# A change to a kernel

A Trainium2 kernel in raw Bass. Each change is traced through the code before it is run; then its result is given, and at the end why.

## The inputs

From the reference program:

~~~python
kernel_name = 'mk_flamingo_gated_d1_seqx_r4_45ca6b'
~~~

The reference program's inputs, by name, type and shape:

~~~text
x: float32 [4, 512, 512]
ctx_512: float32 [4, 64, 128]
g_xattn: float32 [1]
g_ffn: float32 [1]
L0_xattn_Wq: float32 [2048, 512]
L0_xattn_w_kc_q: float32 [16, 128, 384]
L0_xattn_w_kc_kv: float32 [16, 128, 128]
L0_xattn_W_qr: float32 [16, 384, 64]
L0_xattn_W_kr: float32 [16, 128, 64]
L0_xattn_Wo: float32 [512, 2048]
L0_ffn_wq_gate: int32 [1408, 512]
L0_ffn_s_gate: float32 [1408]
L0_ffn_wq_up: int32 [1408, 512]
L0_ffn_s_up: float32 [1408]
L0_ffn_wq_down: int32 [512, 1408]
L0_ffn_s_down: float32 [512]
~~~

## The kernel

This version passes the check below. Parts that the changes do not touch are left out, as marked.

~~~python
import concourse.bass as bass
from concourse import mybir
from contextlib import ExitStack
FP32 = mybir.dt.float32
FP16 = mybir.dt.float16
INT32 = mybir.dt.int32
ALU = mybir.AluOpType
ACT = mybir.ActivationFunctionType
AX = mybir.AxisListType
RMAX = bass.bass_isa.ReduceOp.max
P = 128
B, S, D = 4, 512, 512
H, L = 16, 64
DK = 128
DC = 128
CQ = 384
R = 64
HID = 1408
DCH = D // P
QCH = CQ // P
JCH = HID // P
TPB = S // P
NT = B * TPB
PAIRS = H // 2
BL = B * L
# ... lines 26 to 45 left out
def gated_block(nc, x_d, ctx_d, ctx_swapped_d, cos_d, sin_d, gx_d, gf_d, wq_d, wkcq_d, wkckv_d,
                wqr_d, wkr_d, wo_d, wffn_d, sg_d, su_d, sd_d, out_d):
    ctx = ExitStack()
    with ctx:
        def sb(name, shape, dt):
            return ctx.enter_context(nc.sbuf_tensor(name, shape, dt))
        def sem(name):
            return ctx.enter_context(nc.semaphore(name))
# ... lines 54 to 59 left out
        down_row = sb("down_row", [P, D], FP32)
# ... lines 61 to 102 left out
        wo = v32[:, H * D:2 * H * D].rearrange("p (h n) -> p h n", h=H)
        t2 = work[:, 0:H * BL]
        ex = [work[:, i * HL:(i + 1) * HL] for i in range(2)]
        x2t = work[:, 2048:4096].bitcast(FP16).rearrange("p (s c t) -> p s c t", s=2, c=DCH)
        u_t = work[:, 4096:8192]
        pt = work[:, 4096:6144].bitcast(FP16).rearrange("p (i s q t) -> p i s q t", i=2, s=2, q=PAIRS)
        xn = [work[:, 6144 + i * D:6144 + (i + 1) * D] for i in range(2)]
        xt = work[:, 7168:8192].bitcast(FP16).rearrange("p (i s c t) -> p i s c t", i=2, s=2, c=DCH)
        sil = [work[:, 4096 + i * S:4096 + (i + 1) * S] for i in range(2)]
        hid = [work[:, 5120 + i * S:5120 + (i + 1) * S] for i in range(2)]
        o_sb = [work[:, 6144 + i * D:6144 + (i + 1) * D] for i in range(TPB)]
        junk = g_region[:, 2 * at_end:2 * at_end + 4 * D]
        a1t = g32[:, at_end + 2 * D:at_end + 2 * D + PAIRS * DK].rearrange("p (q k) -> p q k", q=PAIRS)
        krt = spare[:, :].rearrange("p (q n) -> p q n", q=PAIRS)
        xn2 = [spare[:, i * D:(i + 1) * D] for i in range(TPB)]
        def w_hi(m, r):
            return g_region[:, bass.ds(r * B * HL + m * HL, piece_width(r))]
        def staged(r):
            return work[:, 2048 + r % 2 * PIECE:2048 + r % 2 * PIECE + piece_width(r)].bitcast(INT32)
        def staged_again(r):
            at_r = (PPW + r % 2) * B * HL
# ... lines 124 to 126 left out
        def columns(part, m, at_w, width):
            return part(m, at_w // PIECE)[:, at_w % PIECE:at_w % PIECE + width]
        at = PIECES * PIECE
        h_all = v_region[:, at:at + 2 * JCH * S].rearrange("p (s j t) -> p s j t", s=2, j=JCH)
        at += 2 * JCH * S
        w_tmp = v_region[:, at:at + 2 * PIECE].bitcast(FP32)
        def piece_source(m, r):
            return wffn_d[:, bass.ds(m, 1), r * PIECE:r * PIECE + piece_width(r)].rearrange("p a n -> p (a n)")
        psum = ctx.enter_context(nc.psum_tensor("psum", [P, 4096], FP32))
        def slot(n):
            return psum[:, ((n + 3) % 4) * 1024:((n + 3) % 4 + 1) * 1024]
        def scores_ps(i):
            return psum[:, (i % 2) * HL:(i % 2 + 1) * HL]
# ... lines 140 to 145 stand in the diff
            return psum[:, 1024 + (j % 2) * 512:1024 + (j % 2) * 512 + S]
        def bank(i):
            return psum[:, i * 512:(i + 1) * 512]
        def x2t_ps(i):
# ... lines 150 to 155 stand in the diff
            i = names.index(name)
            return sc[:, i:i + 1]
        w_scale = sc[:, 20:23]
        w_inv = sc[:, 23:26]
# ... lines 160 to 168 left out
        x_loaded = [None] + [sem(f"x_loaded{g}") for g in range(1, B)]
        params_loaded = sem("params_loaded")
        piece_loaded = [sem(f"piece_loaded{k}") for k in range(2)]
        out_stored = [sem(f"out_stored{k}") for k in range(TPB)]
# ... lines 173 to 208 left out
        xn_ready = sem("xn_ready")
        xt_filled = sem("xt_filled")
        xt_hi_ready = sem("xt_hi_ready")
# ... lines 212 to 236 left out
        xn2_ready = sem("xn2_ready")
# ... lines 238 to 242 left out
        silu_ready = sem("silu_ready")
        hidden_ready = sem("hidden_ready")
        h_hi_ready = sem("h_hi_ready")
        h_lo_ready = sem("h_lo_ready")
# ... lines 247 to 252 stand in the diff
        def slot_of(stage, n):
            return slot(order.index(f"{stage}{n}"))
        def v_part(s, v):
            return v_all[:, v // 2, s, v % 2 * 2:v % 2 * 2 + 2].rearrange("p b n -> p (b n)")
# ... lines 257 to 260 left out
        def x_tile(t):
            return x_res[:, bass.ds(t, 1), :].rearrange("p a n -> p (a n)")
        block = ctx.enter_context(nc.Block())
        @block.sync
        def _(sp):
            sp.dma_start(ctx_t, ctx_d).then_inc(ctx_loaded, 16)
            sp.dma_start(cos_t, cos_d).then_inc(ctx_loaded, 16)
            for q in range(2):
                half = slice(q * H * R // 2, (q + 1) * H * R // 2)
                sp.dma_start(wkr[:, half], wkr_d[:, half]).then_inc(wkr_loaded[q], 16)
            sp.dma_start(wkckv, wkckv_d).then_inc(wkckv_loaded, 16)
            def load_keys(g):
                sp.dma_start(wqr[:, 4 * g:4 * g + 4], wqr_d[:, 4 * g:4 * g + 4]).then_inc(keys_loaded[g], 16)
                sp.dma_start(wkcq[:, 4 * g:4 * g + 4], wkcq_d[:, 4 * g:4 * g + 4]).then_inc(keys_loaded[g], 16)
            load_keys(0)
            load_keys(1)
            for g, (h0, h1) in enumerate(WO_PARTS):
                sp.dma_start(wo[:, h0:h1], wo_d[:, h0:h1]).then_inc(wo_loaded[g], 16)
            load_keys(2)
            load_keys(3)
            sp.dma_start(gx[:, :], gx_d.partition_broadcast(P)).then_inc(params_loaded, 16)
            sp.dma_start(gf[:, :], gf_d.partition_broadcast(P)).then_inc(params_loaded, 16)
            sp.dma_start(sg[:, :], sg_d).then_inc(params_loaded, 16)
            sp.dma_start(su[:, :], su_d).then_inc(params_loaded, 16)
            sp.dma_start(down_row[:, :], sd_d.partition_broadcast(P)).then_inc(params_loaded, 16)
            for g in range(4):
                sp.dma_start(wq[:, 4 * g:4 * g + 4], wq_d[:, 4 * g:4 * g + 4]).then_inc(wq_loaded[g], 16)
            sp.wait_ge(g_scales_ready, 1)
            for t in range(TPB):
                sp.wait_ge(g_filled, t + 1)
                sp.dma_start(x_tile(t), x_d[:, t, :]).then_inc(first_x_loaded[t], 16)
            for g in range(1, B):
                sp.wait_ge(g_filled, 4 * g + 4)
                sp.dma_start(x_res[:, TPB * g:TPB * g + TPB], x_d[:, TPB * g:TPB * g + TPB]).then_inc(x_loaded[g], 16)
            def load_piece(m, r, wait=True):
                if wait:
                    sp.wait_ge(piece_cast, m * PPW + r - 1)
                    sp.wait_ge(piece_maxed, m * PPW + r - 1)
                sp.dma_start(staged(r), piece_source(m, r)).then_inc(piece_loaded[r % 2], 16)
            load_piece(0, 0, wait=False)
            load_piece(0, 1, wait=False)
            with sp.Fori(0, 2) as m:
# ... lines 303 to 308 left out
            sp.wait_ge(big_ready, 1)
            again = sp.value_load(big[0:1, 0:1], min_val=0, max_val=1)
            with sp.If(again != 0):
                for m in range(3):
                    for r in range(PPW):
                        n = m * PPW + r
# ... lines 315 to 327 stand in the diff
            nc.gpsimd.memset(less_zero[:, :], -ZERO_POINT).then_inc(pool_constants, 1)
            pool.wait_ge(pool_constants, 2)
            nc.gpsimd.affine_select(out=ident[:, :], in_=ident[:, :], compare_op=ALU.not_equal, fill=1.0,
# ... lines 331 to 335 left out
            def probabilities(i, m):
                pool.wait_ge(row_inv_ready, i + 1)
                nc.gpsimd.tensor_tensor(by_head(ex[m]), by_head(ex[m]),
                                        row_inv[:, m, :].unsqueeze(2).to_broadcast([P, H, L]), ALU.mult) \
                    .then_inc(probs_ready, 1)
            for n, inverted, ready in ((0, half_inv_ready, half_probs_ready), (1, row_inv_ready, probs_ready)):
                pool.wait_ge(inverted, 1)
                half = ex_half(n).rearrange("p (h l) -> p h l", h=H // 2)
                nc.gpsimd.tensor_tensor(half, half, row_inv[:, 0, n * H // 2:(n + 1) * H // 2].unsqueeze(2)
                                        .to_broadcast([P, H // 2, L]), ALU.mult).then_inc(ready, 1)
            for k in range(1, TPB):
                probabilities(k, k % 2)
            with pool.Fori(1, B) as g:
# ... lines 349 to 354 left out
            with pool.If(again != 0):
                pool.wait_ge(attn_ready, NT)
                pool.wait_ge(ffn_scales_ready, 1)
                pool.wait_ge(piece_cast, PIECES)
                for n in range(PIECES):
# ... lines 360 to 364 left out
                    nc.gpsimd.tensor_scalar(w_tmp[:, 0:w], staged_again(r), -ZERO_POINT, w_scale[:, m:m + 1],
                                            ALU.add, ALU.mult).then_inc(tmp_ready, 1)
                    pool.wait_ge(tmp_ready, n + 1)
                    nc.gpsimd.tensor_copy(w_hi(m, r), w_tmp[:, 0:w]).then_inc(piece_scaled, 1)
# ... lines 369 to 378 stand in the diff
            act.dma_start(sin_t, sin_d).then_inc(ctx_loaded, 16)
            squared = [0]
            def squares_of(w, loaded, parts, g):
                h0, h1 = parts[g]
# ... lines 383 to 385 left out
                nc.scalar.activation(junk[:, 0:(h1 - h0) * D], w[:, h0:h1, :].rearrange("p h n -> p (h n)"),
# ... lines 387 to 389 left out
            for k in range(2):
                act.wait_ge(kr_filled, k + 1)
                nc.scalar.activation(krt[:, 4 * k:4 * k + 4, :].rearrange("p q n -> p (q n)"), slot_of("kr", k),
                                     ACT.Copy).then_inc(kr_copied, 1)
            for k in range(4):
# ... lines 395 to 398 left out
                nc.scalar.activation(u_t[:, k * 1024:(k + 1) * 1024], slot_of("u", k), ACT.Copy) \
                    .then_inc(u_copied, 1)
            def copy_t2(k):
                act.wait_ge(t2_filled, k + 1)
                nc.scalar.activation(t2[:, k * 1024:(k + 1) * 1024], slot_of("t2_", k), ACT.Copy).then_inc(t2_copied, 1)
            def first_part_of_v(v):
                act.wait_ge(v_filled, v + 1)
                nc.scalar.activation(v_part(0, v), slot_of("v", v), ACT.Copy, scale=s1("v_up")).then_inc(v_hi_ready, 1)
# ... lines 407 to 421 left out
            act.wait_ge(params_loaded, 80)
            nc.scalar.activation(s1("tanh_x"), gx[:, :], ACT.Tanh).then_inc(tanh_ready, 1)
            nc.scalar.activation(s1("tanh_f"), gf[:, :], ACT.Tanh).then_inc(tanh_ready, 1)
# ... lines 425 to 430 stand in the diff
                nc.scalar.activation(g_all[:, 0, :, :, h * L:(h + 1) * L].rearrange("p c b l -> p (c b) l"),
                                     slot_of("g", h).rearrange("p (m l) -> p m l", l=L),
                                     ACT.Copy, scale=s1("g_up")).then_inc(g_hi_ready, 1)
                if h == H - 4:
                    act.wait_ge(ln_ready, 1)
# ... lines 436 to 449 stand in the diff
                    act.wait_ge(pt_filled, i)
                    nc.scalar.activation(pt[:, (k + 1) % 2, 0].rearrange("p q t -> p (q t)"), pt_ps, ACT.Copy,
                                         scale=P_SCALE).then_inc(pt_hi_ready, 1)
                if scores and (not isinstance(i, int) or i >= 2):
                    if k == 2 and ln_count is not None:
                        act.wait_ge(ln_ready, ln_count)
                    normalise(xn[k % 2], (i + 2) % NT).then_inc(xn_ready, 1)
                if scores:
                    if isinstance(i, int) and i == 0:
                        for n, shifted, ready in ((0, half_shifted_ready, half_exp_ready),
                                                  (1, shifted_ready, exp_ready)):
                            act.wait_ge(shifted, 1)
                            nc.scalar.activation(ex_half(n), ex_half(n), ACT.Exp, scale=s1("exp_scale")) \
                                .then_inc(ready, 1)
                    else:
                        act.wait_ge(shifted_ready, i + 1)
                        nc.scalar.activation(ex[k % 2], ex[k % 2], ACT.Exp, scale=s1("exp_scale")) \
                            .then_inc(exp_ready, 1)
# ... lines 468 to 473 left out
            for k in range(TPB):
                attention_period(k, k, True, k >= 1, 2)
            act.wait_ge(pool_constants, 2)
            with act.Fori(1, B - 1) as g:
                for k in range(TPB):
                    attention_period(g * TPB + k, k, True, True, g + 2)
                    cast_pieces(g - 1, k)
            for k in range(TPB):
                attention_period((B - 1) * TPB + k, k, True, True)
                cast_pieces(B - 2, k)
                normalise(xn2[k], k).then_inc(xn2_ready, 1)
            def first_parts_of_x2t(b, ps):
                for i in range(TPB):
                    act.wait_ge(x2t_filled, b * TPB + i + 1)
# ... lines 488 to 511 stand in the diff
            def by_batch(a):
                return a.rearrange("p (b l) -> p b l", b=B)
            nc.vector.tensor_tensor(by_batch(kvt[:, :]), by_batch(ctx_t),
                                    cos_t.unsqueeze(1).to_broadcast([P, B, L]), ALU.mult).then_inc(rope_step, 1)
            nc.vector.tensor_tensor(by_batch(ctx_s), by_batch(ctx_s),
                                    sin_t.unsqueeze(1).to_broadcast([P, B, L]), ALU.mult).then_inc(rope_step, 1)
            dve.wait_ge(rope_step, 2)
            nc.vector.tensor_tensor(kvt[:, :], kvt[:, :], ctx_s, ALU.add).then_inc(kv_ready, 1)
# ... lines 520 to 533 left out
            def sum_of_parts(k, k0, k1):
                dve.wait_ge(squares_ready, k1)
                nc.vector.tensor_reduce(tens_max[:, k:k + 1], part_sum[:, k0:k1], AX.X, ALU.add) \
                    .then_inc(tensor_max, 1)
            def fold_bound(first):
                step(nc.vector.tensor_scalar(s1("t0"), all_max[:, first:first + 1], all_max[:, first:first + 1],
                                             float(DK) ** 2, ALU.mult, ALU.mult))
            def fold_scales(first, up, ready):
                squares, t0, t1 = all_max[:, first + 1:first + 2], s1("t0"), s1("t1")
                step(nc.vector.tensor_scalar(t0, t0, squares, TINY, ALU.mult, ALU.max))
                step(nc.vector.tensor_scalar(t1.bitcast(INT32), t0.bitcast(INT32), 1, None, ALU.logical_shift_right))
                step(nc.vector.tensor_scalar(t1.bitcast(INT32), t1.bitcast(INT32), -1.0, float(0x5F3759DF),
                                             ALU.mult, ALU.add))
                nc.vector.tensor_scalar(s1(up), t1, 0.9 * TOP, None, ALU.mult).then_inc(ready, 1)
                dve.wait_ge(ready, 1)
# ... lines 549 to 599 left out
            step(nc.vector.tensor_tensor(s1("attn_gain"), s1("tanh_x"), s1("v_down"), ALU.mult))
            NEWTONS = 3
            LN_STEPS = 3 + 4 * NEWTONS + 1
            def normalisation(call, sets, scale, bias, stages=range(NEWTONS + 2)):
# ... lines 604 to 606 left out
                for stage in stages:
                    done = [0 if stage == 0 else 3 + 4 * (stage - 1)]
                    def after(instruction):
                        instruction.then_inc(ln_step, 1)
                        done[0] += 1
                        dve.wait_ge(ln_step, call * LN_STEPS + done[0])
                    if stage == 0:
                        after(nc.vector.tensor_scalar(v, var, EPS, None, ALU.add))
                        after(nc.vector.tensor_scalar(y.bitcast(INT32), v.bitcast(INT32), 1, None,
                                                      ALU.logical_shift_right))
                        after(nc.vector.tensor_scalar(y.bitcast(INT32), y.bitcast(INT32), -1.0, float(0x5F3759DF),
                                                      ALU.mult, ALU.add))
                    elif stage <= NEWTONS:
                        after(nc.vector.tensor_tensor(c, y, y, ALU.mult))
                        after(nc.vector.tensor_tensor(c, c, v, ALU.mult))
                        after(nc.vector.tensor_scalar(c, c, -0.5, 1.5, ALU.mult, ALU.add))
                        after(nc.vector.tensor_tensor(y, y, c, ALU.mult))
                    else:
                        after(nc.vector.tensor_scalar(scale, y, X_SCALE, None, ALU.mult))
                        nc.vector.scalar_tensor_tensor(out=bias, in0=mean, scalar=-1.0, in1=scale,
                                                       op0=ALU.mult, op1=ALU.mult).then_inc(ln_ready, 1)
            def of_batch(a, b):
                return a[:, bass.ds(b * TPB, TPB)].unsqueeze(1)
            def of_batches(a, b):
                return a[:, bass.ds(b * TPB, 3 * TPB)].rearrange("p (s t) -> p s t", s=3)[:, 0:3:2, :]
            def hold():
                dve.wait_ge(params_loaded, 80)
            def x_statistics(t, m, done, count):
                nc.vector.bn_stats(x_stats[:, m, :], x_tile(t)).then_inc(done, 1)
                hold()
                dve.wait_ge(done, count)
                nc.vector.bn_aggr(meanvar[:, 1, m, :], x_stats[:, m, :]).then_inc(meanvar_ready, 1)
            def first_normalisation(stages):
# ... lines 640 to 646 stand in the diff
                dve.wait_ge(g_hi_ready, h + 1)
                nc.vector.scalar_tensor_tensor(
                    out=g_all[:, 1, :, :, h * L:(h + 1) * L].rearrange("p c b l -> p (c b) l"),
                    in0=slot_of("g", h).rearrange("p (m l) -> p m l", l=L), scalar=s1("g_up"),
                    in1=g_all[:, 0, :, :, h * L:(h + 1) * L].rearrange("p c b l -> p (c b) l"),
                    op0=ALU.mult, op1=ALU.subtract).then_inc(g_lo_ready, 1)
# ... lines 653 to 664 left out
            def first_tile():
                hh = H // 2
                for n, scores, maxed, shifted in (
                        (0, half_scores_ready, half_max_ready, half_shifted_ready),
                        (1, scores_ready, row_max_ready, shifted_ready)):
                    half = scores_ps(0)[:, n * 512:(n + 1) * 512].rearrange("p (h l) -> p h l", h=hh)
                    rows = row_max[:, 0, n * hh:(n + 1) * hh]
                    dve.wait_ge(scores, 1)
                    nc.vector.tensor_reduce(rows, half, AX.X, ALU.max).then_inc(maxed, 1)
                    dve.wait_ge(maxed, 1)
                    nc.vector.tensor_tensor(ex_half(n).rearrange("p (h l) -> p h l", h=hh), half,
                                            rows.unsqueeze(2).to_broadcast([P, hh, L]), ALU.subtract) \
                        .then_inc(shifted, 1)
                for n, exped, summed, inverted in ((0, half_exp_ready, half_sum_ready, half_inv_ready),
                                                   (1, exp_ready, row_sum_ready, row_inv_ready)):
                    rows = slice(n * hh, (n + 1) * hh)
                    dve.wait_ge(exped, 1)
                    nc.vector.tensor_reduce(row_sum[:, 0, rows], ex_half(n).rearrange("p (h l) -> p h l", h=hh),
                                            AX.X, ALU.add).then_inc(summed, 1)
                    dve.wait_ge(summed, 1)
                    nc.vector.reciprocal(row_inv[:, 0, rows], row_sum[:, 0, rows]).then_inc(inverted, 1)
            def attention_period(i, k, scores, probs, attn):
                m = k % 2
                if scores:
                    second_part_of_rows(i + 1, k + 1)
                if scores and isinstance(i, int) and i == 0:
                    first_tile()
                    return
                if scores:
                    dve.wait_ge(scores_ready, i + 1)
                    nc.vector.tensor_reduce(row_max[:, m, :], by_head(scores_ps(k)), AX.X, ALU.max) \
                        .then_inc(row_max_ready, 1)
                    dve.wait_ge(row_max_ready, i + 1)
                    nc.vector.tensor_tensor(by_head(ex[m]), by_head(scores_ps(k)),
                                            row_max[:, m, :].unsqueeze(2).to_broadcast([P, H, L]),
                                            ALU.subtract).then_inc(shifted_ready, 1)
                if probs:
                    dve.wait_ge(pt_hi_ready, i)
                    nc.vector.scalar_tensor_tensor(out=pt[:, (k + 1) % 2, 1].rearrange("p q t -> p (q t)"),
                                                   in0=pt_ps, scalar=P_SCALE,
                                                   in1=pt[:, (k + 1) % 2, 0].rearrange("p q t -> p (q t)"),
                                                   op0=ALU.mult, op1=ALU.subtract).then_inc(pt_lo_ready, 1)
                if scores:
                    dve.wait_ge(exp_ready, i + 1)
                    nc.vector.tensor_reduce(row_sum[:, m, :], by_head(ex[m]), AX.X, ALU.add) \
                        .then_inc(row_sum_ready, 1)
                    dve.wait_ge(row_sum_ready, i + 1)
                    nc.vector.reciprocal(row_inv[:, m, :], row_sum[:, m, :]).then_inc(row_inv_ready, 1)
                if attn:
                    dve.wait_ge(attn_ready, i - 1)
                    nc.vector.scalar_tensor_tensor(out=x_tile(i - 2), in0=out_ps, scalar=s1("attn_gain"),
                                                   in1=x_tile(i - 2), op0=ALU.mult, op1=ALU.add) \
                        .then_inc(x1_ready, 1)
                    hold()
                    dve.wait_ge(x1_ready, i - 1)
                    nc.vector.bn_stats(x1_stats[:, (k + 2) % TPB, :], x_tile(i - 2)).then_inc(x1_stats_ready, 1)
                    hold()
                    dve.wait_ge(x1_stats_ready, i - 1)
                    nc.vector.bn_aggr(meanvar[:, 0, (k + 2) % TPB, :], x1_stats[:, (k + 2) % TPB, :]) \
                        .then_inc(x1_meanvar_ready, 1)
            def maxima_of_pieces(m, k):
                for r in PIECES_OF_PERIOD[k]:
                    dve.wait_ge(piece_loaded[r % 2], m * (16 * PPW // 2) + 16 * (r // 2 + 1))
                    nc.vector.tensor_reduce(ffn_max[:, bass.ds(m * PPW + r, 1)], staged(r), AX.X, ALU.max,
                                            apply_absolute_value=True).then_inc(piece_maxed, 1)
            def next_statistics(g, k):
                if k < 2:
                    for m in (2 * k, 2 * k + 1):
                        if isinstance(g, int):
# ... lines 734 to 736 left out
            for k in range(TPB):
                attention_period(k, k, True, k >= 1, k >= 2)
# ... lines 739 to 741 left out
                if k == 1:
                    dve.wait_ge(meanvar_ready, 2 * TPB)
                    normalisation(1, slice(1, 2), of_batch(ln_scale, 1), of_batch(ln_bias, 1))
            for g in range(2, B):
                dve.wait_ge(x_loaded[g], 16)
            with dve.Fori(1, B - 1) as g:
                for k in range(TPB):
                    attention_period(g * TPB + k, k, True, True, True)
                    next_statistics(g, k)
                    if k == 1:
                        dve.wait_ge(x1_meanvar_ready, g * TPB)
                        dve.wait_ge(meanvar_ready, g * TPB + 2 * TPB)
                        normalisation(g + 1, slice(0, 2), of_batches(ln_scale, g - 1), of_batches(ln_bias, g - 1))
                    maxima_of_pieces(g - 1, k)
            for k in range(TPB):
                attention_period((B - 1) * TPB + k, k, True, True, True)
                if k == 1:
                    dve.wait_ge(x1_meanvar_ready, (B - 1) * TPB)
                    normalisation(B, slice(0, 1), of_batch(ln_scale, B - 2), of_batch(ln_bias, B - 2))
                maxima_of_pieces(B - 2, k)
            def second_parts_of_x2t(b, ps):
                for i in range(TPB):
                    dve.wait_ge(x2t_hi_ready, b * TPB + i + 1)
                    nc.vector.tensor_tensor(x2t[:, 1, :, i * P:(i + 1) * P],
# ... lines 766 to 773 stand in the diff
            dve.wait_ge(piece_maxed, PIECES)
            nc.vector.tensor_reduce(tens_max[:, 4:7], ffn_max[:, :].rearrange("p (m n) -> p m n", m=3),
                                    AX.X, ALU.max).then_inc(tensor_max, 1)
# ... lines 777 to 780 left out
            step(nc.vector.tensor_scalar(w_bound, all_max[:, 4:7], ZERO_POINT, None, ALU.add))
            step(nc.vector.reciprocal(w_scale, w_bound))
            step(nc.vector.tensor_scalar(w_scale, w_scale, EXACT, 1.0, ALU.mult, ALU.subtract))
            step(nc.vector.tensor_tensor(w_scale, w_scale, w_big, ALU.mult))
            step(nc.vector.tensor_scalar(w_scale, w_scale, 1.0, None, ALU.add))
            step(nc.vector.reciprocal(w_inv, w_scale))
            step(nc.vector.tensor_tensor(s1("t0"), w_bound[:, 0:1], w_bound[:, 1:2], ALU.mult))
            step(nc.vector.tensor_tensor(s1("t0"), s1("t0"), all_max[:, 7:8], ALU.mult))
            step(nc.vector.tensor_scalar(s1("h_bound"), s1("t0"), float(D) * D, TINY, ALU.mult, ALU.max))
            step(nc.vector.reciprocal(s1("t1"), s1("h_bound")))
            step(nc.vector.tensor_scalar(s1("gate_k"), w_inv[:, 0:1], 1.0 / X_SCALE, None, ALU.mult))
            step(nc.vector.tensor_scalar(s1("up_k"), w_inv[:, 1:2], s1("t1"), TOP / X_SCALE, ALU.mult, ALU.mult))
            step(nc.vector.tensor_scalar(s1("down_k"), w_inv[:, 2:3], s1("h_bound"), 1.0 / TOP, ALU.mult, ALU.mult))
            step(nc.vector.tensor_tensor(s1("down_k"), s1("down_k"), s1("tanh_f"), ALU.mult))
            step(nc.vector.tensor_scalar(sg[:, :], sg[:, :], s1("gate_k"), None, ALU.mult))
            step(nc.vector.tensor_scalar(su[:, :], su[:, :], s1("up_k"), None, ALU.mult))
            nc.vector.tensor_scalar(down_row[:, :], down_row[:, :], s1("down_k"), None, ALU.mult) \
                .then_inc(ffn_scales_ready, 1)
            attention_period(NT + 1, 1, False, False, True)
            dve.wait_ge(x1_meanvar_ready, NT)
            normalisation(B + 1, slice(0, 1), of_batch(ln_scale, B - 1), of_batch(ln_bias, B - 1))
# ... lines 802 to 808 stand in the diff
                    nc.vector.scalar_tensor_tensor(out=hid[j % 2], in0=up_ps(j), scalar=su[:, j:j + 1],
                                                   in1=sil[j % 2], op0=ALU.mult, op1=ALU.mult) \
                        .then_inc(hidden_ready, 1)
# ... lines 812 to 822 stand in the diff
            for _ in range(WARM_UPS):
                nc.tensor.transpose(pt_ps[:, 0:P], ident[:, :], ident[:, :])
            pe.wait_ge(kv_ready, 1)
            for q in range(PAIRS):
                if q % 4 == 0:
                    pe.wait_ge(wkr_loaded[q // 4], 16)
                last = nc.tensor.matmul(slot_of("kr", q // 4)[:, q % 4 * BL:(q % 4 + 1) * BL], wkr[:, q * P:(q + 1) * P], kvt[:, :],
                                        start=True, stop=True)
                if q % 4 == 3:
                    last.then_inc(kr_filled, 1)
            def make_u(k):
                for h in range(4 * k, 4 * k + 4):
                    last = nc.tensor.matmul(slot_of("u", k)[:, (h % 4) * BL:(h % 4 + 1) * BL],
                                            wkckv[:, h * DK:(h + 1) * DK], kvt[:, :], start=True, stop=True)
                last.then_inc(u_filled, 1)
            def make_a1(k):
                for q in range(4 * k, 4 * k + 4):
                    if q % 2 == 0:
                        pe.wait_ge(keys_loaded[q // 2], 32)
                    for c in range(QCH):
                        for h in (2 * q, 2 * q + 1):
                            half = (h % 2) * R
                            last = nc.tensor.matmul(slot_of("a1_", k)[half:half + R, q % 4 * DK:(q % 4 + 1) * DK],
                                                    wqr[:, h, c, :], wkcq[:, h, c, :],
                                                    start=c == 0, stop=c == QCH - 1)
                last.then_inc(a1_filled, 1)
            def make_t2(k):
                for h in range(4 * k, 4 * k + 4):
                    half = (h % 2) * R
                    at_h = (t2_at(h) % 4) * BL
                    last = nc.tensor.matmul(slot_of("t2_", k)[:, at_h:at_h + BL], a1t[half:half + R, h // 2, :],
                                            krt[half:half + R, h // 2, :], start=True, stop=True)
                last.then_inc(t2_filled, 1)
            def make_v(v):
# ... lines 857 to 859 left out
                for m in range(2):
                    b = v % 2 * 2 + m
                    for h in (2 * q, 2 * q + 1):
                        half = (h % 2) * L
                        at_u = h * BL + b * L
                        last = nc.tensor.matmul(slot_of("v", v)[half:half + L, m * D:(m + 1) * D],
                                                u_t[:, at_u:at_u + L], wo[:, h, :], start=True, stop=True)
                last.then_inc(v_filled, 1)
# ... lines 868 to 904 left out
            def transpose_rows(dst, src):
                for c in range(DCH):
                    last = nc.tensor.transpose(dst[:, c * P:(c + 1) * P], src[:, c * P:(c + 1) * P], ident[:, :])
# ... lines 908 to 916 stand in the diff
                    pe.wait_ge(v_lo_ready, 2 * PAIRS - 3 + h)
                else:
                    pe.wait_ge(g_lo_ready, h - 3)
                for c in range(DCH):
                    last = nc.tensor.matmul(slot_of("g", h)[:, c * BL:(c + 1) * BL], wq[:, h, c * P:(c + 1) * P],
                                            t2[:, t2_at(h) * BL:(t2_at(h) + 1) * BL], start=True, stop=True)
                last.then_inc(g_filled, 1)
            def g_at(s, c, b, n):
                return g_region[:, bass.ds((s * DCH + c) * B * HL + b * HL + n * 512, 512)]
            def v_at(q, s, b):
                return v_region[:, bass.ds((q * 2 + s) * B * D + b * D, D)]
# ... lines 928 to 936 stand in the diff
                        pe.wait_ge(g_lo_ready, H - 2)
                        for n in range(HL // 512):
                            if n == 1:
                                last.then_inc(half_scores_ready, 1)
                                pe.wait_ge(g_lo_ready, H)
                            for c in range(DCH):
                                for sx, sy in ((0, 0), (0, 1), (1, 0)):
                                    last = nc.tensor.matmul(scores_ps(k)[:, n * 512:(n + 1) * 512],
                                                            xt[:, m, sx, c, :], g_at(sy, c, b, n),
                                                            start=c == 0 and sx + sy == 0,
                                                            stop=c == DCH - 1 and sx == 1)
                    else:
                        for c in range(DCH):
                            for sx, sy in ((0, 0), (0, 1), (1, 0)):
                                for n in range(HL // 512):
                                    last = nc.tensor.matmul(scores_ps(k)[:, n * 512:(n + 1) * 512],
                                                            xt[:, m, sx, c, :], g_at(sy, c, b, n),
                                                            start=c == 0 and sx + sy == 0,
                                                            stop=c == DCH - 1 and sx == 1)
                    last.then_inc(scores_ready, 1)
                if probs:
                    if isinstance(i, int) and i == 1:
                        pe.wait_ge(half_probs_ready, 1)
                    pe.wait_ge(probs_ready, i)
                    if not isinstance(i, int) or i >= 2:
                        pe.wait_ge(pt_lo_ready, i - 1)
                    for q in range(PAIRS):
                        last = nc.tensor.transpose(pt_ps[:, q * P:(q + 1) * P],
                                                   ex[(k + 1) % 2][:, q * P:(q + 1) * P], ident[:, :])
                    last.then_inc(pt_filled, 1)
                if attn:
                    pe.wait_ge(pt_lo_ready, i - 1)
                    if not isinstance(i, int) or i >= 3:
                        pe.wait_ge(x1_ready, i - 2)
                    bb = b if k % TPB >= 2 else b - 1
                    for q in range(PAIRS):
                        for sx, sy in ((0, 0), (0, 1), (1, 0)):
                            last = nc.tensor.matmul(out_ps, pt[:, k % 2, sx, q, :], v_at(q, sy, bb),
                                                    start=q == 0 and sx + sy == 0,
                                                    stop=q == PAIRS - 1 and sx == 1)
                    last.then_inc(attn_ready, 1)
            for k in range(TPB):
                attention_period(k, k, 0, True, k >= 1, k >= 2)
            with pe.Fori(1, B) as g:
                for k in range(TPB):
                    attention_period(g * TPB + k, k, g, True, True, True)
            def transpose_batch(b, ps):
                for i in range(TPB):
# ... lines 985 to 991 stand in the diff
                                                     (1, up_ps(j), up_filled, hidden_ready)):
                            if j >= 2:
# ... lines 994 to 1019 stand in the diff
            attention_period(NT + 1, 1, B, False, False, True)
            pe.wait_ge(pt_lo_ready, NT)
            pe.wait_ge(xt_lo_ready, NT + 1)
            pe.wait_ge(piece_cast, PIECES)
# ... lines 1024 to 1030 left out
def kernel(x, ctx_512, g_xattn, g_ffn, L0_xattn_Wq, L0_xattn_w_kc_q, L0_xattn_w_kc_kv, L0_xattn_W_qr,
# ... lines 1032 to 1046 left out
    laid = [
        ("x", a["x"].reshape(NT, P, D).transpose(1, 0, 2)),
# ... lines 1049 to 1054 left out
        ("wq", a["wq"].reshape(H, DK, D).transpose(1, 0, 2)),
# ... lines 1056 to 1059 left out
        ("wo", a["wo"].T.reshape(H, DK, D).transpose(1, 0, 2)),
        ("wffn", np.stack([a["wg"].T.reshape(DCH, P, HID).transpose(1, 0, 2).reshape(P, W_COLS),
# ... lines 1062 to 1078 left out
~~~

## The check

Each version is built for the chip and then run in the instruction-level simulator with its race detector on. The run must end, and the outputs must be finite and agree with the reference within bounds. A version can fail by a data race, a semaphore race, a deadlock, NaN or inf, wrong values, a read of memory that it has not written, or a refusal by the build. The simulator fills memory that was never written with NaN and refuses most reads of bytes that still belong to an earlier tile. The race detector takes semaphore waits and drains, with what follows from them, as order. Queue order serves between TensorE's matmuls and transposes, except in the row-tile case below; on another engine it does not order a compute instruction's write after an earlier compute instruction's read, whatever the distance. It also counts as data races, when nothing orders them, two engines on one PSUM bank and 32-partition quadrant, reads included; two matmuls from different row tiles of one tiling mode into one bank and quadrant; and two Pool instructions in which different Q7 cores both read or both write the same 16 partitions, the cores being counted from each operand's start partition. A wait on an engine's compute instruction covers its earlier compute instructions. Most reads of SBUF or PSUM bytes last written under another tensor's name are refused, padding included.

## Change 1, to the kernel above

~~~diff
--- before.py
+++ after.py
@@ -140,6 +140,8 @@
         pt_ps = psum[:, 2048:3072]
         out_ps = psum[:, 3072:3584]
         xt_ps = psum[:, 3584:4096]
+        def rows_ps(t):
+            return out_ps if isinstance(t, int) and t == 1 else xt_ps
         def gate_ps(j):
             return psum[:, (j % 2) * 512:(j % 2) * 512 + S]
         def up_ps(j):
@@ -150,6 +152,8 @@
             return bank((4, 5, (JCH - 2) % 2, 2 + (JCH - 2) % 2)[i])
         def down_ps(i):
             return psum[:, 3072 + (i % 2) * 512:3072 + (i % 2) * 512 + D]
+        def last_ps(n):
+            return (bank(0), down_ps(TPB - 1))[n]
         names = ["g_up", "exp_scale", "v_up", "v_down", "tanh_x", "tanh_f",
                  "attn_gain", "t0", "t1", "h_bound", "h_up", "gate_k", "up_k", "down_k"]
         def s1(name):
@@ -247,6 +251,9 @@
         down_filled = sem("down_filled")
         down_scaled = sem("down_scaled")
         out_ready = sem("out_ready")
+        half_down_filled = sem("half_down_filled")
+        half_down_scaled = sem("half_down_scaled")
+        half_out_ready = sem("half_out_ready")
         order = ["kr0", "kr1", "u0", "u1", "u2", "a1_0", "u3", "t2_0", "t2_1"]
         order += [f"v{v}" for v in range(PAIRS - 1)] + ["a1_1", f"v{PAIRS - 1}", "t2_2", "t2_3"]
         order += [f"v{v}" for v in range(PAIRS, 2 * PAIRS)] + [f"g{h}" for h in range(H)]
@@ -315,13 +322,21 @@
                         if n >= 2:
                             sp.wait_ge(piece_split, n - 1)
                         sp.dma_start(staged_again(r), piece_source(m, r)).then_inc(piece_loaded[r % 2], 16)
-            with sp.Fori(0, B) as b:
+            def store(b, i):
+                sp.wait_ge(out_ready, b * TPB + i + 1)
+                sp.dma_start(out_d[:, bass.ds(b * TPB + i, 1), :], o_sb[i].rearrange("p (a n) -> p a n", a=1)) \
+                    .then_inc(out_stored[i], 16)
+            with sp.Fori(0, B - 1) as b:
                 for i in range(TPB):
-                    sp.wait_ge(out_ready, b * TPB + i + 1)
-                    sp.dma_start(out_d[:, bass.ds(b * TPB + i, 1), :], o_sb[i].rearrange("p (a n) -> p a n", a=1)) \
-                        .then_inc(out_stored[i], 16)
+                    store(b, i)
+            for i in range(TPB - 1):
+                store(B - 1, i)
+            for ready, count, n in ((half_out_ready, 1, 0), (out_ready, NT, 1)):
+                half = slice(n * D // 2, (n + 1) * D // 2)
+                sp.wait_ge(ready, count)
+                sp.dma_start(out_d[:, NT - 1, half], o_sb[TPB - 1][:, half]).then_inc(out_stored[TPB - 1], 16)
             for i in range(TPB):
-                sp.wait_ge(out_stored[i], 16 * (B + 1))
+                sp.wait_ge(out_stored[i], 16 * (B + 1 + (i == TPB - 1)))
         @block.gpsimd
         def _(pool):
             nc.gpsimd.memset(ident[:, :], 0.0).then_inc(pool_constants, 1)
@@ -369,10 +384,6 @@
                     pool.wait_ge(piece_scaled, n + 1)
                     nc.gpsimd.tensor_tensor(w_lo(m, r), w_tmp[:, 0:w], w_hi(m, r), ALU.subtract) \
                         .then_inc(piece_split, 1)
-            with pool.Fori(0, B) as b:
-                for i in range(TPB):
-                    pool.wait_ge(down_scaled, b * TPB + i + 1)
-                    nc.gpsimd.tensor_tensor(o_sb[i], o_sb[i], x_tile(b * TPB + i), ALU.add).then_inc(out_ready, 1)
         @block.scalar
         def _(act):
             act.dma_start(ctx_s, ctx_swapped_d).then_inc(ctx_loaded, 16)
@@ -425,6 +436,10 @@
             def normalise(dst, t):
                 return nc.scalar.activation(dst, x_tile(t), ACT.Identity, scale=ln_scale[:, bass.ds(t, 1)],
                                             bias=ln_bias[:, bass.ds(t, 1)])
+            def first_part_of_rows(t, k):
+                act.wait_ge(xt_filled, t + 1)
+                nc.scalar.activation(xt[:, k % 2, 0].rearrange("p c t -> p (c t)"), rows_ps(t), ACT.Copy) \
+                    .then_inc(xt_hi_ready, 1)
             act.wait_ge(g_scales_ready, 1)
             for h in range(H):
                 act.wait_ge(g_filled, h + 1)
@@ -436,14 +451,10 @@
                     for t in range(2):
                         normalise(xn[t], t).then_inc(xn_ready, 1)
                 if h == H - 2:
-                    act.wait_ge(xt_filled, 1)
-                    nc.scalar.activation(xt[:, 0, 0].rearrange("p c t -> p (c t)"), xt_ps, ACT.Copy) \
-                        .then_inc(xt_hi_ready, 1)
+                    first_part_of_rows(0, 0)
             def attention_period(i, k, scores, probs, ln_count=None):
                 if scores:
-                    act.wait_ge(xt_filled, i + 2)
-                    nc.scalar.activation(xt[:, (k + 1) % 2, 0].rearrange("p c t -> p (c t)"), xt_ps, ACT.Copy) \
-                        .then_inc(xt_hi_ready, 1)
+                    first_part_of_rows(i + 1, k + 1)
                     if isinstance(i, int) and i < 2:
                         normalise(xn[k % 2], i + 2).then_inc(xn_ready, 1)
                 if probs:
@@ -488,24 +499,28 @@
                     nc.scalar.activation(x2t[:, 0, :, i * P:(i + 1) * P],
                                          ps(i).rearrange("p (c t) -> p c t", c=DCH), ACT.Copy) \
                         .then_inc(x2t_hi_ready, 1)
+            attention_period(NT, 0, False, True)
             act.wait_ge(piece_cast, PIECES)
             act.wait_ge(piece_maxed, PIECES)
             first_parts_of_x2t(0, bank)
-            attention_period(NT, 0, False, True)
             act.wait_ge(ffn_scales_ready, 1)
-            with act.Fori(0, B) as b:
+            def batch(b, last):
                 for j in range(JCH):
                     act.wait_ge(gate_filled, b * JCH + j + 1)
                     nc.scalar.activation(sil[j % 2], gate_ps(j), ACT.Silu, scale=sg[:, j:j + 1]) \
                         .then_inc(silu_ready, 1)
                     act.wait_ge(hidden_ready, b * JCH + j + 1)
                     nc.scalar.activation(h_all[:, 0, j, :], hid[j % 2], ACT.Copy).then_inc(h_hi_ready, 1)
-                    if j in (1, 3, 5, 7):
+                    if j in (1, 3, 5, 7) and not last:
                         if j == 1:
                             act.wait_ge(ln_ready, B + 2)
                         i = j // 2
-                        normalise(xn2[i], (b * TPB + TPB + i) % NT).then_inc(xn2_ready, 1)
-                first_parts_of_x2t(b + 1, x2t_ps)
+                        normalise(xn2[i], b * TPB + TPB + i).then_inc(xn2_ready, 1)
+                if not last:
+                    first_parts_of_x2t(b + 1, x2t_ps)
+            with act.Fori(0, B - 1) as b:
+                batch(b, False)
+            batch(B - 1, True)
         @block.vector
         def _(dve):
             dve.wait_ge(ctx_loaded, 64)
@@ -640,7 +655,7 @@
                 normalisation(0, slice(1, 2), of_batch(ln_scale, 0), of_batch(ln_bias, 0), stages)
             def second_part_of_rows(i, k):
                 dve.wait_ge(xt_hi_ready, i + 1)
-                nc.vector.tensor_tensor(xt[:, k % 2, 1].rearrange("p c t -> p (c t)"), xt_ps,
+                nc.vector.tensor_tensor(xt[:, k % 2, 1].rearrange("p c t -> p (c t)"), rows_ps(i),
                                         xt[:, k % 2, 0].rearrange("p c t -> p (c t)"),
                                         ALU.subtract).then_inc(xt_lo_ready, 1)
             for h in range(H):
@@ -766,8 +781,9 @@
                                             ps(i).rearrange("p (c t) -> p c t", c=DCH),
                                             x2t[:, 0, :, i * P:(i + 1) * P], ALU.subtract) \
                         .then_inc(x2t_lo_ready, 1)
+            attention_period(NT, 0, False, True, False)
             second_parts_of_x2t(0, bank)
-            attention_period(NT, 0, False, True, True)
+            attention_period(NT, 0, False, False, True)
             step(nc.vector.tensor_tensor(sgsu[:, :], sg[:, :], su[:, :], ALU.mult))
             nc.vector.tensor_reduce(tens_max[:, 7:8], sgsu[:, :], AX.X, ALU.max,
                                     apply_absolute_value=True).then_inc(tensor_max, 1)
@@ -802,7 +818,7 @@
             for i in range(TPB):
                 dve.sem_inc(out_stored[i], 16)
             dve.wait_ge(ffn_scales_ready, 1)
-            with dve.Fori(0, B) as b:
+            def batch(b, last):
                 for j in range(JCH):
                     dve.wait_ge(up_filled, b * JCH + j + 1)
                     dve.wait_ge(silu_ready, b * JCH + j + 1)
@@ -812,11 +828,29 @@
                     dve.wait_ge(h_hi_ready, b * JCH + j + 1)
                     nc.vector.tensor_tensor(h_all[:, 1, j, :], hid[j % 2], h_all[:, 0, j, :], ALU.subtract) \
                         .then_inc(h_lo_ready, 1)
-                second_parts_of_x2t(b + 1, x2t_ps)
-                for i in range(TPB):
+                if not last:
+                    second_parts_of_x2t(b + 1, x2t_ps)
+                for i in range(TPB - last):
                     dve.wait_ge(down_filled, b * TPB + i + 1)
                     dve.wait_ge(out_stored[i], 16 * (b + 1))
                     nc.vector.tensor_tensor(o_sb[i], down_ps(i), down_row[:, :], ALU.mult).then_inc(down_scaled, 1)
+                    dve.wait_ge(down_scaled, b * TPB + i + 1)
+                    nc.vector.tensor_tensor(o_sb[i], o_sb[i], x_tile(b * TPB + i), ALU.add).then_inc(out_ready, 1)
+            with dve.Fori(0, B - 1) as b:
+                batch(b, False)
+            batch(B - 1, True)
+            i = TPB - 1
+            dve.wait_ge(out_stored[i], 16 * B)
+            for filled, scaled, ready, n in ((half_down_filled, half_down_scaled, half_out_ready, 0),
+                                             (down_filled, down_scaled, out_ready, 1)):
+                half = slice(n * D // 2, (n + 1) * D // 2)
+                count = NT if n else 1
+                dve.wait_ge(filled, count)
+                nc.vector.tensor_tensor(o_sb[i][:, half], last_ps(n)[:, half], down_row[:, half], ALU.mult) \
+                    .then_inc(scaled, 1)
+                dve.wait_ge(scaled, count)
+                nc.vector.tensor_tensor(o_sb[i][:, half], o_sb[i][:, half], x_tile(NT - 1)[:, half], ALU.add) \
+                    .then_inc(ready, 1)
         @block.tensor
         def _(pe):
             pe.wait_ge(ident_ready, 1)
@@ -908,9 +942,10 @@
                 return last
             for h in range(H):
                 if h == H - 1:
-                    pe.wait_ge(xn_ready, 1)
+                    pe.wait_ge(xn_ready, 2)
                     pe.wait_ge(g_lo_ready, H - 3)
-                    transpose_rows(xt_ps, xn[0]).then_inc(xt_filled, 1)
+                    for t in range(2):
+                        transpose_rows(rows_ps(t), xn[t]).then_inc(xt_filled, 1)
                 if h % 4 == 0:
                     pe.wait_ge(wq_loaded[h // 4], 16)
                 if h < 4:
@@ -928,9 +963,11 @@
             def attention_period(i, k, b, scores, probs, attn):
                 if scores:
                     m = k % 2
-                    pe.wait_ge(xn_ready, i + 2)
+                    if not (isinstance(i, int) and i == 0):
+                        pe.wait_ge(xn_ready, i + 2)
                     pe.wait_ge(xt_lo_ready, i + 1)
-                    transpose_rows(xt_ps, xn[(k + 1) % 2]).then_inc(xt_filled, 1)
+                    if not (isinstance(i, int) and i == 0):
+                        transpose_rows(xt_ps, xn[(k + 1) % 2]).then_inc(xt_filled, 1)
                     if not isinstance(i, int) or i >= 2:
                         pe.wait_ge(shifted_ready, i - 1)
                     if isinstance(i, int) and i == 0:
@@ -985,7 +1022,7 @@
                     pe.wait_ge(xn2_ready, b * TPB + i + 1)
                     transpose_rows(ps(i), xn2[i]).then_inc(x2t_filled, 1)
             def feed_forward(parts):
-                with pe.Fori(0, B) as b:
+                def batch(b, last):
                     pe.wait_ge(x2t_lo_ready, b * TPB + TPB)
                     for j in range(JCH):
                         for m, ps, filled, freed in ((0, gate_ps(j), gate_filled, silu_ready),
@@ -994,26 +1031,35 @@
                                 pe.wait_ge(freed, b * JCH + j - 1)
                             for c in range(DCH):
                                 for sx, w in parts:
-                                    last = nc.tensor.matmul(ps, columns(w, m, c * HID + j * P, P), x2t[:, sx, c, :],
+                                    done = nc.tensor.matmul(ps, columns(w, m, c * HID + j * P, P), x2t[:, sx, c, :],
                                                             start=c == 0 and (sx, w) == parts[0],
                                                             stop=c == DCH - 1 and (sx, w) == parts[-1])
-                            last.then_inc(filled, 1)
-                    pe.wait_ge(silu_ready, b * JCH + JCH - 1)
-                    pe.wait_ge(hidden_ready, b * JCH + JCH - 1)
-                    transpose_batch(b + 1, x2t_ps)
+                            done.then_inc(filled, 1)
+                    if not last:
+                        pe.wait_ge(silu_ready, b * JCH + JCH - 1)
+                        pe.wait_ge(hidden_ready, b * JCH + JCH - 1)
+                        transpose_batch(b + 1, x2t_ps)
                     pe.wait_ge(h_lo_ready, b * JCH + JCH - 1)
                     for i in range(TPB):
                         if i >= 2:
                             pe.wait_ge(down_scaled, b * TPB + i - 1)
-                        for j in range(JCH):
-                            if i == 0 and j == JCH - 1:
-                                pe.wait_ge(h_lo_ready, b * JCH + JCH)
-                            for sx, w in parts:
-                                last = nc.tensor.matmul(down_ps(i), h_all[:, sx, j, i * P:(i + 1) * P],
-                                                        columns(w, 2, j * D, D),
-                                                        start=j == 0 and (sx, w) == parts[0],
-                                                        stop=j == JCH - 1 and (sx, w) == parts[-1])
-                        last.then_inc(down_filled, 1)
+                        halves = 2 if last and i == TPB - 1 else 1
+                        for n in range(halves):
+                            width = D // halves
+                            for j in range(JCH):
+                                if i == 0 and j == JCH - 1:
+                                    pe.wait_ge(h_lo_ready, b * JCH + JCH)
+                                for sx, w in parts:
+                                    done = nc.tensor.matmul((last_ps(n) if halves == 2 else down_ps(i))
+                                                            [:, n * width:(n + 1) * width],
+                                                            h_all[:, sx, j, i * P:(i + 1) * P],
+                                                            columns(w, 2, j * D + n * width, width),
+                                                            start=j == 0 and (sx, w) == parts[0],
+                                                            stop=j == JCH - 1 and (sx, w) == parts[-1])
+                            done.then_inc(down_filled if n == halves - 1 else half_down_filled, 1)
+                with pe.Fori(0, B - 1) as b:
+                    batch(b, False)
+                batch(B - 1, True)
             pe.wait_ge(shifted_ready, NT)
             transpose_batch(0, bank)
             attention_period(NT, 0, B, False, True, True)
~~~

### Trace

1. Hunks in order.
- `rows_ps(t)`: `out_ps` (bank 6) for t = 1, otherwise `xt_ps` (bank 7).
- `last_ps(n)`: bank 0, or `down_ps(3)` (bank 7).
- Three new `half_*` semaphores.
- SP: last batch peeled, tile 15 stored in halves, final waits on `out_stored`.
- Pool: residual-add loop removed, with its `down_scaled` waits.
- ACT: `first_part_of_rows` reads `rows_ps`; `attention_period(NT, ...)` moves above the piece waits; last batch peeled.
- DVE: `rows_ps(i)`; period NT split around `second_parts_of_x2t(0, bank)`; residual add moved here; half tail.
- PE: rows 0 and 1 transposed at h = 15; period 0 drops its transpose; last batch peeled; tile 15 in two halves.

2. Early transpose into bank 6. Is the bank still being read? `order` has 9+7+4+8 = 28 entries before g0, so g(h) uses slot (h+3)%4. Banks 6 and 7 are slot 3, used by g0, g4, g8, g12. PE waits `g_lo_ready >= H - 3` = 13, so the DVE read of g12 is complete, and that read waited `g_hi_ready >= 13`, covering ACT's. g15 goes to banks 4, 5. `xn_ready >= 2`: ACT raises it twice at h = 12, needing only `g_filled >= 13`, so no cycle. The slot is free when both transposes write.

3. Readers of rows. ACT at h = 14 waits `xt_filled >= 1` and reads bank 7 while PE may write bank 6, a different bank. Period 0: `first_part_of_rows(1, 1)` waits `xt_filled >= 2`, reads bank 6; DVE `second_part_of_rows(1, 1)` waits `xt_hi_ready >= 2`, reads bank 6. PE period 1 waits `xn_ready >= 3` and `xt_lo_ready >= 2`, writes bank 7, `xt_filled` = 3, which is ACT's t+1 for t = 2. The first attention write to `out_ps` is in period 2, after `xt_lo_ready >= 3`. ACT's `normalise(xn[0], 2)` follows its wait `xt_filled >= 2`, so both transposes have read `xn`. Inside `Fori`, t is not an int and gives `xt_ps`, matching PE. Every pair has its wait.

4. Period NT reordered. PE order: `transpose_batch(0, bank)`, then period 16: `probs_ready >= 16`, `pt_lo_ready >= 15`, `pt_filled` = 16, then `x1_ready >= 14`. ACT now waits `pt_filled >= 16` before copying x2t. Does `transpose_batch(0)` need those copies? The printed body waits only `xn2_ready`, raised four times in ACT's periods 12 to 15, and banks 0 to 3 are distinct. DVE: `pt_hi_ready >= 16`, `pt_lo_ready` = 16, `x2t_hi_ready` 1 to 4, then `attn_ready >= 15`. ACT's `piece_cast` and `piece_maxed` waits still stand before the x2t writes over `staged`, and `piece_maxed` completes in DVE's periods 12 to 15. No cycle forms.

5. Store counts. Seeds give `out_stored[i]` = 16. After batch b's store it is 16(b+2); DVE waits 16(b+1) before overwriting `o_sb[i]`: 16, 32, 48, 64. Tiles 0 to 2 end at 80 = 16·5. Tile 3 reaches 64 after batch 2, and two halves make 96 = 16·6, the final wait. Can the second half pass the value 64 ambiguously? The tail wait on 64 precedes both halves' issue, through `half_out_ready` and `out_ready`. Only the full 96 is awaited afterwards. `out_ready` is 15 after batch 3's three tiles and 16 after half 1, as is `down_scaled`; `down_filled` likewise. The counts agree.

6. Residual add on DVE. `dve.wait_ge(down_scaled, b * TPB + i + 1)` separates the multiply from the add, which the Trainium skill, "VectorE: DVE Perf Modes", says a same-engine read-after-write needs. Both inputs are SBUF from partition 0. `x_tile(15)` was last written in DVE's period 17, followed by `x1_ready >= 16`. The removed Pool waits ordered only Pool's own add. Later ACT reads of `x_tile` are other reads. ACT's `xn2_ready` total drops to 16, and PE's last wait is 3·4+3+1 = 16.

7. Down banks across batches. Tiles 0 and 1 of batch b have no `down_scaled` wait. PE first waits `h_lo_ready >= b*11+10`, raised by DVE instructions issued after batch b−1's multiplies; a wait on an engine's compute instruction covers its earlier compute instructions. Tile 2 waits `down_scaled >= b*4+1`, tile 3 `>= b*4+2`. Banks 6 and 7 are ordered.

8. Half 0 into bank 0. Bank 0 is `gate_ps(10)` (10%2 = 0), read by ACT's Silu at j = 10 of batch 3. In batch 3 the `silu_ready` wait is skipped. Is the read done? At i = 0, j = 10 PE waits `h_lo_ready >= 44`. DVE's subtraction at j = 10 follows `silu_ready >= 44`, so the Silu has completed. Bank 0 was not an `x2t_ps` bank: (JCH−2)%2 = 1 gives banks 4, 5, 1, 3. Columns 0:256, fp32, `start` at j = 0; the group is closed before half 1 starts in bank 7, so no written-bits are cleared midway.

9. Half 1 into bank 7, columns 256:512. Tile 13 (i = 1) used bank 7; PE waited `down_scaled >= 14` at i = 3. DVE reads bank 0 after `half_down_filled >= 1` while PE writes bank 7, and may read bank 6 for tile 14 while PE writes bank 0: always distinct banks. DVE reads `last_ps(1)[:, 256:512]` after `down_filled >= 16`, exactly the written columns.

10. Weight columns. `columns(w, 2, j*512 + n*256, 256)` lies inside the former range j·512 to (j+1)·512, which was one in-piece slice, so it crosses no piece. The output half n pairs with `down_row[:, half]` and `x_tile(15)[:, half]`. Values agree.

11. The call site of `feed_forward` (lines 1024 to 1030) is left out, as is `piece_width`; peeling adds a second copy of each batch body, and `TPB - last` evaluates to 3 with `last` True.

12. The half-0 store reads `o_sb[3][:, 0:256]` while DVE writes columns 256:512, disjoint bytes; the DRAM halves are disjoint too.

13. Weighing. No fault follows from the printed lines. The residual risks are the unseen lines and two stores in flight on `out_stored[3]`, awaited only at their total. The riskiest new access is PE's write into bank 0 for half 0, closed by `pe.wait_ge(h_lo_ready, b * JCH + JCH)` through DVE's `silu_ready` wait. The version is expected to pass.

Verdict before the run: it passes the check (chance of passing: 82 in 100).

### Result

The version passed the check.

## Why change 1 passed

A near version failed with a data race:

~~~text
PsumBankConflict: PSUM bank conflict (core 0): DVE READ(psum) and the earlier PE WRITE(psum) both use PSUM bank 7, partitions 0-31, and nothing orders them: the earlier instruction is PE instruction #2339 and engine DVE is only synchronized with PE instructions through #2319.
Prior Instruction I-4938 :  PE Matmult out=[dt.float32@psum_set+3840:[[4096, 128], [1, 256]]] in=[dt.float16@g_region_set+19200:[[32768, 128], [1, 256]], dt.float16@v_region_set+29056:[[32768, 128], [1, 128]]] start_tensor_calc=False stop_tensor_calc=False tile_size=(128, 128) tile_position=(0, 0) 
[cut]
~~~

From that version to this one:

~~~diff
--- before.py
+++ after.py
@@ -153,4 +153,6 @@
         def down_ps(i):
             return psum[:, 3072 + (i % 2) * 512:3072 + (i % 2) * 512 + D]
+        def last_ps(n):
+            return (bank(0), down_ps(TPB - 1))[n]
         names = ["g_up", "exp_scale", "v_up", "v_down", "tanh_x", "tanh_f",
                  "attn_gain", "t0", "t1", "h_bound", "h_up", "gate_k", "up_k", "down_k"]
@@ -845,5 +847,5 @@
                 count = NT if n else 1
                 dve.wait_ge(filled, count)
-                nc.vector.tensor_tensor(o_sb[i][:, half], down_ps(i)[:, half], down_row[:, half], ALU.mult) \
+                nc.vector.tensor_tensor(o_sb[i][:, half], last_ps(n)[:, half], down_row[:, half], ALU.mult) \
                     .then_inc(scaled, 1)
                 dve.wait_ge(scaled, count)
@@ -1049,5 +1051,6 @@
                                     pe.wait_ge(h_lo_ready, b * JCH + JCH)
                                 for sx, w in parts:
-                                    done = nc.tensor.matmul(down_ps(i)[:, n * width:(n + 1) * width],
+                                    done = nc.tensor.matmul((last_ps(n) if halves == 2 else down_ps(i))
+                                                            [:, n * width:(n + 1) * width],
                                                             h_all[:, sx, j, i * P:(i + 1) * P],
                                                             columns(w, 2, j * D + n * width, width),
~~~

The easiest place to break is the split of tile 15's down projection into halves. PE raises `half_down_filled` after half 0 and goes straight on to half 1, while DVE reads half 0 after waiting only on that semaphore. `last_ps(n)` returns `(bank(0), down_ps(TPB - 1))[n]`, so half 0 sits in bank 0 and half 1 in bank 7 (3072 + 512 = 3584 = 7·512).

The near version used `down_ps(i)` for both halves. Its message names a PE matmul at `psum_set+3840` with 256 columns, which is 3584 + 256, half 1, and a DVE read of bank 7. The printed part does not show that read's operands, but the half-0 multiply by `down_row` is the only DVE read of bank 7 that no wait orders with half 1. The columns are disjoint, but the check counts two engines on one bank and quadrant as a race, and the Trainium skill, "PSUM — Partial Sum Buffer", states that a different address in the same bank and quadrant still collides on the chip. In the kernel before the change, DVE read `down_ps(i)` only after `down_filled` for the whole tile.

Bank 0 is free because its last reader, the Silu of `gate_ps(10)`, is covered by `pe.wait_ge(h_lo_ready, b * JCH + JCH)` = 44, which follows DVE's `silu_ready` wait at 44.

The trace in hindsight. Steps 8 and 9 decided it: bank 0 is freed through `h_lo_ready >= 44`, and DVE's read of half 0 runs beside PE's write of half 1 in "always distinct banks", the property the near version lacked. One clause is false: step 2 says that the `xn_ready` raises at h = 12 need only `g_filled >= 13`, but ACT also waits `ln_ready >= 1` there, which DVE raises in lines partly left out; the run shows that no deadlock follows. The result settles, for the simulator, the doubt of steps 5 and 13 about two stores in flight on `out_stored[3]`, and the left-out call site noted in step 11. Step 2's mapping of g(h) to a slot rested on the printed `order` and `slot`; step 4 rested on `cast_pieces` and `PIECES_OF_PERIOD`, whose definitions are left out.

To carry over. When a matmul output is split into parts so that another engine can read the first while PE writes the second, check that the parts lie in different PSUM banks (or quadrants), not merely different columns, and that the borrowed bank's last reader is covered by a wait.
